# A change to a kernel

A Trainium2 kernel in raw Bass. Each change is traced through the code before it is run; then its result is given, and at the end why.

## The inputs

From the reference program:

~~~python
kernel_name = 'mk_prb_d1_jaxref_r8_0198f3'
~~~

The reference program's inputs, by name, type and shape:

~~~text
L0_attn_x: float32 [8, 512, 128]
L0_attn_Wq: float32 [128, 128]
L0_attn_bq: float32 [128]
L0_attn_Wk: float32 [128, 128]
L0_attn_bk: float32 [128]
L0_attn_Wv: float32 [128, 128]
L0_attn_bv: float32 [128]
L0_attn_Wo: float32 [128, 128]
L0_attn_bo: float32 [128]
L0_attn_attn_scale: float32 [1]
L0_ffn_Wr: float32 [128, 8]
L0_ffn_W1: float32 [8, 128, 512]
L0_ffn_b1: float32 [8, 512]
L0_ffn_W2: float32 [8, 512, 128]
L0_ffn_b2: float32 [8, 128]
L0_ffn_fw1: float32 [128, 512]
L0_ffn_fb1: float32 [512]
L0_ffn_fw2: float32 [512, 128]
L0_ffn_fb2: float32 [128]
~~~

## The kernel

This version passes the check below. Parts that the changes do not touch are left out, as marked.

~~~python
from contextlib import ExitStack
import concourse.bass as bass
from concourse import mybir
ALU = mybir.AluOpType
ACT = mybir.ActivationFunctionType
AX = mybir.AxisListType
F32 = mybir.dt.float32
BF16 = mybir.dt.bfloat16
I32 = mybir.dt.int32
P = 128
B, T = 8, 512
TOK = B * T
# ... lines 13 to 15 left out
G = 4
W = 32
CHUNK = 64
F = 512
FC = F // P
E, TOPK = 8, 2
CAP = max(int(1.25 * (1024 * TOPK / E)), 4)
SLOTS = E * CAP
ST = [(0, P), (P, P), (2 * P, CAP - 2 * P)]
# ... lines 25 to 30 left out
SROWS = QROWS + 2
# ... lines 32 to 43 left out
def moe_attention_kernel(nc, x, Wq, bq, Wk, bk, Wv, bv, Wo, bo, attn_scale,
# ... lines 45 to 54 left out
    with ctx:
        def sb(name, shape, dt=F32, c=ctx):
            return c.enter_context(nc.sbuf_tensor(name, shape, dt))
        def banks(name, n, c, dt=F32):
            return c.enter_context(nc.psum_tensor(name, [P, n, 512], dt))
# ... lines 60 to 65 left out
        ident = sb("ident", [P, P])
# ... lines 67 to 74 left out
        NBR = E * FC + FC + 2
# ... lines 76 to 87 left out
        fw2_s = sb("fw2_s", [P, FC, P], c=c1)
        hfb = sb("hfb", [P, FC, T], c=c1)
# ... lines 90 to 122 left out
        pt = banks("pt", 1, c1)
        pq = banks("pq", 2, c1)
        pl = banks("pl", 1, c1)
        ph = banks("ph", 2, c1)
        pw = banks("pw", 1, c1)
        py = banks("py", 1, c1)
# ... lines 129 to 171 left out
        s_xtc = sem("xgT_ready")
        s_h2 = sem("expert_h_in_psum")
        s_g2 = sem("expert_gelu_done")
# ... lines 175 to 188 left out
        B1C, FB1C, BQC, BKC = 0, E * FC, E * FC + FC, E * FC + FC + 1
        NG1 = 4
        with c1, nc.Block() as block:
            @block.sync
            def _(sp):
                sp.sem_inc(s_st[0], 1)
                sp.sem_inc(s_st[1], 1)
                for c in range(4):
# ... lines 197 to 199 left out
                    if c == 0:
                        for n, w in enumerate((Wq, Wk, Wv, Wo)):
                            sp.dma_start(wn[:, n, :], w).then_inc(s_wn, 16)
                        sp.dma_start(brows[0:E * FC, :], b1.rearrange("e (c p) -> (e c) p", p=P)).then_inc(s_rows, 16)
                        sp.dma_start(brows[FB1C:FB1C + FC, :], fb1.rearrange("(c p) -> c p", p=P)).then_inc(s_rows, 16)
# ... lines 205 to 216 left out
                for half in range(2):
                    sp.dma_start(xg_d.rearrange("(a p n) c -> a p (n c)", a=2, p=P)[half],
# ... lines 219 to 241 left out
            def _(pool):
                ch = Count(s_c0)
                pool.sem_inc(s_xnc, 1)
                ch.inc(pool.memset(ident[:, :], 0.0))
# ... lines 246 to 252 left out
                pool.affine_select(out=ident[:, :], in_=ident[:, :], compare_op=ALU.not_equal, fill=1.0,
# ... lines 254 to 256 left out
                for lo, base, step, channel, fill in ((CHUNK, -CHUNK, 0, 1, 0.0), (CHUNK, CHUNK, 1, -1, 0.0),
                                                      (0, 0, 1, -1, 0.0), (0, CHUNK - 1, 0, -1, HUGE)):
                    half = keep_min[:, lo:lo + CHUNK]
                    ch.inc(pool.affine_select(out=half, in_=half, compare_op=ALU.is_ge, fill=fill, base=base,
# ... lines 261 to 292 left out
            def _(dve):
# ... lines 294 to 347 left out
                def fallback_out(m):
                    dve.wait_ge(s_y, m + 1)
                    dve.tensor_tensor(yfb_all[:, m * TPB:(m + 1) * TPB, :] if isinstance(m, int)
                                      else yfb_all[:, bass.ds(m * TPB, TPB), :],
                                      py[:, 0, :].rearrange("p (j c) -> p j c", c=P),
# ... lines 353 to 403 left out
                for e in range(E):
# ... lines 405 to 411 left out
                    step(dve.scalar_tensor_tensor(out=ovf[:, :], in0=rank[:, :], scalar=float(CAP),
                                                  in1=elig[:, a, :], op0=ALU.is_gt, op1=ALU.mult))
                    step(dve.tensor_tensor(fb, fb, ovf[:, :], ALU.max))
                    step(dve.tensor_scalar(slotk[:, :, e], rank[:, :], float(e * CAP - 1), None, ALU.add))
# ... lines 416 to 426 left out
            def _(act):
                act.wait_ge(s_wt, 1)
                act.activation(wT[:, :, :], pq[:, 0, :].rearrange("p (w c) -> p w c", c=P), ACT.Copy).then_inc(s_wtc, 1)
                act.wait_ge(s_wt, 2)
                act.activation(bT[:, :], pl[:, 0, 0:NBR], ACT.Copy).then_inc(s_wtc, 1)
                for c, bank in enumerate((pq[:, 1, :], ph[:, 0, :], ph[:, 1, :])):
                    act.wait_ge(s_wt, 3 + c)
                    n = min(512, NBC - c * 512)
                    act.activation(bc[:, c * 512:c * 512 + n], bank[:, 0:n], ACT.Copy).then_inc(s_wtc, 1)
                act.sem_inc(s_g, 1)
                act.wait_ge(s_wtc, 5)
                act.sem_inc(s_wtc, 1)
                with act.Fori(0, B // 2) as i:
                    for k in range(2):
                        n = 2 * i + k
                        act.wait_ge(s_tr, n + 2)
                        act.wait_ge(s_st[k], 48 * i + 1)
                        act.activation(xnT[:, k, :], pt[:, 0, :], ACT.Copy).then_inc(s_xnT, 1)
                        for m in range(2):
                            act.wait_ge(s_qs, 2 * n + m + 2)
                            act.activation(parts[:, k, m, 0, :], qs[:, m, :], ACT.Copy).then_inc(s_p1, 1)
                        for m in range(2):
                            act.wait_ge(s_r1, 2 * n + m + 1)
                            act.activation(parts[:, k, m, 1, :], rem[:, m, :], ACT.Copy).then_inc(s_p2, 1)
                        for c in range(FC):
                            act.wait_ge(s_h, FC * n + c + 1)
                            act.activation(hfb[:, c, :], ph[:, c % 2, :], ACT.Gelu,
                                           bias=bT[:, FB1C + c:FB1C + c + 1]).then_inc(s_g, 1)
                act.wait_ge(s_z, 1)
                act.activation(pr[:, :, :], tmp[:, :, :], ACT.Exp).then_inc(s_e, 1)
            @block.tensor
            def _(pe):
                pe.sem_inc(s_tr, 1)
                pe.wait_ge(s_const, 6)
                pe.wait_ge(s_wn, 64)
                for w in range(4):
                    mm = pe.transpose(pq[:, 0, w * P:(w + 1) * P], wn[:, w, :], ident[:, :])
                mm.then_inc(s_wt, 1)
                pe.wait_ge(s_rows, 16 * 9)
                pe.transpose(pl[:, 0, 0:NBR], brows[:, :], ident[0:NBR, 0:NBR]).then_inc(s_wt, 1)
                for c, bank in enumerate((pq[:, 1, :], ph[:, 0, :], ph[:, 1, :])):
                    n = min(512, NBC - c * 512)
                    pe.matmul(bank[:, 0:n], ones_row[:, :], bcrow[:, c * 512:c * 512 + n],
                              start=True, stop=True).then_inc(s_wt, 1)
                pe.wait_ge(s_wl, 16)
                pe.wait_ge(s_wtc, NG1 + 2)
                pe.wait_ge(b_w, 32)
                def fb_first(n, k):
                    for c in range(FC):
                        pe.wait_ge(s_g, FC * n + max(c - 1, 0) + 1)
                        pe.matmul(ph[:, c % 2, :], fw1_s[:, c * P:(c + 1) * P], xnT[:, k % 2, :],
                                  start=True, stop=True).then_inc(s_h, 1)
                def fb_second(m, tiles):
                    if 0 in tiles:
                        pe.wait_ge(s_g, FC * m + FC + 1)
                        pe.wait_ge(s_yc, m + 1)
                    for t in tiles:
                        for c in range(FC):
                            mm = pe.matmul(py[:, 0, t * P:(t + 1) * P], hfb[:, c, t * P:(t + 1) * P],
                                           fw2_s[:, c, :], start=(c == 0), stop=(c == FC - 1))
                    if TPB - 1 in tiles:
                        mm.then_inc(s_y, 1)
                def batch(n, k, first=False):
                    pe.wait_ge(s_xn, n + 1)
                    for j in range(TPB):
                        mm = pe.transpose(pt[:, 0, j * P:(j + 1) * P], xn_s[:, k % 2, j, :], ident[:, :])
                    mm.then_inc(s_tr, 1)
                    if not first:
                        fb_second(n - 1, (0, 1))
                    pe.wait_ge(s_xnT, n + 1)
                    pe.wait_ge(s_qs, 2 * n + 1)
                    for m in range(2):
                        pe.matmul(pq[:, m, :], wT[:, m, :], xnT[:, k % 2, :], start=True, stop=True).then_inc(s_qk, 1)
                    pe.wait_ge(s_lc, n + 1)
                    for j in range(TPB):
                        mm = pe.matmul(pl[:, 0, j * E:(j + 1) * E], xnT[:, k % 2, j * P:(j + 1) * P], wr_s[:, :],
                                       start=True, stop=True)
                    mm.then_inc(s_lg, 1)
                    if not first:
                        fb_second(n - 1, (2, 3))
                    fb_first(n, k)
                batch(0, 0, first=True)
                with pe.Fori(0, B // 2 - 1) as i:
                    for k in (1, 2):
                        batch(2 * i + k, k)
                batch(B - 1, 1)
                fb_second(B - 1, range(TPB))
                for e in range(E):
                    a = e % 2
                    pe.wait_ge(s_el, e + 1)
                    pe.matmul(pw[:, 0, 0:NT], ones_bf[:, :], escan[:, a, :], start=True, stop=False)
# ... lines 518 to 523 stand in the diff
        w2_s = sb("w2_s", [P, 2, FC, P], c=cm)
        xg_s = sb("xg_s", [P, 2, 3, P], c=cm)
        xgT = sb("xgT", [P, 2, CAP], c=cm)
        y_s = sb("y_s", [P, 2, 3, P], c=cm)
        hide = sb("hide", [P, P], BF16, c=cm)
        ident_bf = sb("ident_bf", [P, P], BF16, c=cm)
        blkmax = sb("blkmax", [P, 2, H * 10], c=cm)
        cp = sb("cp", [P, 2, 8, P], BF16, c=cm)
        half = sb("half", [P, 2, HS, 8, P // 2], BF16, c=cm)
        quarter = sb("quarter", [P, HS, 8, P // 4], BF16, c=cm)
        eighth = sb("eighth", [P, HS, 8, P // 8], BF16, c=cm)
# ... lines 535 to 544 stand in the diff
        b_cp = sem("b_odd_slot_copied")
        b_h = sem("b_odd_slot_halved")
        b_q = sem("b_odd_maxima_steps")
        b_n = sem("b_negated_maxima")
        b_hi = sem("b_shift_high")
        b_sh = sem("b_shift_ready")
        b_t = sem("b_shift_in_psum")
        b_tc = sem("b_shiftT_ready")
        b_st = [sem(f"b_shift_stored{i}") for i in range(2)]
        def slot_pieces(s):
            out, at = [], 0
            for h in range(H):
                for qt in range(TPB):
                    done, n = 0, TPB - qt
                    while done < n:
                        g = at // 8
                        m = min(n - done, 4 - at % 4)
                        if g == s:
                            out.append((h, qt, qt + done, m, at % 8))
                        at += m
                        done += m
            return out
        with cm, nc.Block() as block:
            @block.sync
            def _(sp):
                def next_qk(p, k):
                    sp.wait_ge(b_s, p * NS + NS)
                    sp.sem_inc(s_pass, 1)
                    load_qk(sp, B - 1 - p, 1 - k, b_ld[1 - k])
                HB = B // 4
                with sp.Fori(1, HB) as i:
                    for k in range(2):
                        next_qk(2 * i + k, k)
                sp.wait_ge(s_sc, 16 * TOPK * NT)
                with sp.Fori(0, HB) as i:
                    for k in range(2):
                        next_qk(B // 2 + 2 * i + k, k)
                        for j in range(2):
                            e = 2 * (2 * i + k) + j
                            sp.wait_ge(s_y2, e + 1)
                            sp.sem_inc(s_pass, 1)
                            sp.dma_start(w1_s[:, j, :], W1.rearrange("e d f -> (e d) f")[bass.ds(e * P, P), :]).then_inc(s_we[j], 16)
                            sp.dma_start(w2_s[:, j, :, :],
                                         W2.rearrange("e f d -> (e f) d")[bass.ds(e * F, F), :].rearrange("(c p) n -> p c n", p=P)).then_inc(s_we[j], 16)
                            sp.dma_start(xg_s[:, j, 0:2, :],
                                         xg_d[bass.ds(e * CAP, 2 * P), :].rearrange("(s p) c -> p s c", p=P)).then_inc(s_we[j], 16)
                            sp.dma_start(xg_s[0:CAP - 2 * P, j, 2, :],
                                         xg_d[bass.ds(e * CAP + 2 * P, CAP - 2 * P), :]).then_inc(s_we[j], 16)
            @block.gpsimd
            def _(pool):
                ch = Count(s_c1)
                pool.sem_inc(s_yst, 2)
                ch.inc(pool.memset(hide[:, :], 0.0))
                ch.inc(pool.memset(ident_bf[:, :], 0.0))
                ch.wait(pool)
                pool.affine_select(out=ident_bf[:, :], in_=ident_bf[:, :], compare_op=ALU.not_equal, fill=1.0,
                                   base=0, pattern=[[-1, P]], channel_multiplier=1).then_inc(b_c, 1)
                for lo, base, step, channel, fill in ((0, 0, -1, 1, MASKED), (0, CHUNK - 1, 0, -1, MASKED),
                                                      (CHUNK, -CHUNK, -1, 1, MASKED), (CHUNK, -CHUNK, 0, 1, 0.0)):
                    half = hide[:, lo:lo + CHUNK]
                    ch.inc(pool.affine_select(out=half, in_=half, compare_op=ALU.is_ge, fill=fill, base=base,
                                              pattern=[[step, CHUNK]], channel_multiplier=channel))
                    ch.wait(pool)
                pool.sem_inc(b_c, 1)
                for t in range(NT):
                    for a in range(TOPK):
                        pool.indirect_dma_start(
                            out=xg_d[:, :], out_offset=bass.IndirectOffsetOnAxis(ap=idx[:, a, t:t + 1], axis=0),
                            in_=xn_all[:, t, :], in_offset=None,
                            bounds_check=SLOTS - 1, oob_is_err=False).then_inc(s_sc, 16)
                with pool.Fori(0, E // 2) as i:
                    for k in range(2):
                        e = 2 * i + k
                        pool.wait_ge(s_y2c, e + 2)
                        pool.dma_start(y_d[bass.ds(e * CAP, 2 * P), :].rearrange("(s p) c -> p s c", p=P),
                                       y_s[:, k, 0:2, :]).then_inc(s_ys[k], 16)
                        pool.dma_start(y_d[bass.ds(e * CAP + 2 * P, CAP - 2 * P), :],
                                       y_s[0:CAP - 2 * P, k, 2, :]).then_inc(s_ys[k], 16)
                        pool.wait_ge(s_ys[k], 32 * i + 32)
# ... lines 624 to 630 stand in the diff
                dve.sem_inc(s_y2c, 1)
                def odd_maxima(n, k, h, step):
                    dve.wait_ge(b_q, 3 * (2 * n + h) + step + 1)
                    if step == 0:
                        dve.wait_ge(b_h, 2 * HS * n + HS * (h + 1) + 2)
                        dve.tensor_tensor(quarter[:, :, :, :], half[:, h, :, :, 0:P // 4], half[:, h, :, :, P // 4:],
                                          ALU.max).then_inc(b_q, 1)
                    elif step == 1:
                        dve.tensor_tensor(eighth[:, :, :, :], quarter[:, :, :, 0:P // 8], quarter[:, :, :, P // 8:],
                                          ALU.max).then_inc(b_q, 1)
# ... lines 641 to 666 stand in the diff
                        ins = dve.tensor_reduce(negm[:, :, qt], v[:, :, at:at + TPB - qt], AX.X, ALU.max, negate=True)
                        at += TPB - qt
                        ins.then_inc(b_n, 1)
                    dve.wait_ge(b_n, TPB * n + TPB)
                    dve.wait_ge(b_t, n + 1)
                    dve.tensor_copy(shift[:, 0, :, :], negm[:, :, :]).then_inc(b_hi, 1)
                    dve.wait_ge(b_hi, n + 1)
                    dve.tensor_tensor(shift[:, 1, :, :], negm[:, :, :], shift[:, 0, :, :], ALU.subtract).then_inc(b_sh, 1)
                def expert_out(e, j):
                    dve.wait_ge(s_y2, e + 3)
                    dve.wait_ge(s_yst, e + 1)
                    dve.tensor_tensor(y_s[:, j, 0:2, :], py[:, 0, 0:2 * P].rearrange("p (s c) -> p s c", c=P),
                                      bc[:, bass.ds(e * P, P)].unsqueeze(1).to_broadcast([P, 2, P]), ALU.add)
                    dve.tensor_tensor(y_s[0:CAP - 2 * P, j, 2, :], py[0:CAP - 2 * P, 0, 2 * P:3 * P],
                                      bc[0:CAP - 2 * P, bass.ds(e * P, P)], ALU.add).then_inc(s_y2c, 1)
                with dve.Fori(0, B // 4) as i:
                    for k in range(2):
                        n = 2 * i + k
                        maxima(n, k, {})
# ... lines 686 to 693 stand in the diff
                act.sem_inc(b_cp, 1)
                act.sem_inc(s_g2, 1)
                act.sem_inc(b_st[0], 1)
# ... lines 697 to 713 stand in the diff
                        n = 2 * i + k
                        for s in range(1, NS, 2):
                            copy_odd(n, s)
                        act.wait_ge(b_st[k], 16 * i + 1)
                        shift_rows(n, k, i)
                with act.Fori(0, B // 4) as i:
                    for k in range(2):
                        n = 2 * i + k
                        for s in range(NS):
                            j, o = s // (NS // 2), s % (NS // 2)
                            if s % 2:
# ... lines 725 to 731 stand in the diff
                        shift_rows(B // 2 + n, k, i)
                for k in range(2):
                    act.wait_ge(b_st[k], 16 * (B // 2) + 1)
            @block.tensor
            def _(pe):
                pe.sem_inc(b_s, 2 * NS)
                pe.sem_inc(b_t, 1)
                pe.sem_inc(s_y2, 2)
                pe.wait_ge(b_c, 2)
                def scores(n, k, s):
# ... lines 742 to 754 stand in the diff
                    mm.then_inc(b_s, 1)
                def batch_maxima(n, k, i, between):
                    pe.wait_ge(b_ld[1 - k], 16 * 18 * (i + 1))
                    for s in range(NS):
                        scores(n, k, s)
                        for piece in between.get(s, ()):
# ... lines 761 to 784 stand in the diff
                                       w2_s[:, j, c, :], start=(c == 0), stop=(c == FC - 1))
                    if s == len(ST) - 1 and h == 1:
                        mm.then_inc(s_y2, 1)
                with pe.Fori(0, B // 4) as i:
                    for k in range(2):
                        n = 2 * i + k
                        batch_maxima(n, k, i, {})
                with pe.Fori(0, B // 4) as i:
                    for k in range(2):
                        n = 2 * i + k
                        between = {}
                        for j in range(2):
                            e, o = 2 * n + j, 10 * j
                            between.setdefault(o, []).append(lambda e=e, j=j: ex_turn(e, j, n))
                            for c in range(FC):
                                between.setdefault(o + 1 + c, []).append(lambda e=e, j=j, c=c: ex_first(e, j, c))
# ... lines 801 to 807 stand in the diff
        pb = sb("pb", [P, RING, UNIT], c=c2)
        o_raw = sb("o_raw", [P, 2, T], c=c2)
        rd = sb("rd", [P, 2, TPB, G], c=c2)
        oq = sb("oq", [P, 2, TPB, H, D], c=c2)
        oT = sb("oT", [P, T], c=c2)
        idx_s = sb("idx_s", [P, 2, TOPK, TPB], I32, c=c2)
        acc = sb("acc", [P, 2, TPB, P], c=c2)
        acc2 = sb("acc2", [P, 2, TPB, P], c=c2)
        res = sb("res", [P, 2, TPB, P], c=c2)
        ps = banks("ps", 4, c2)
        po = banks("po", 2, c2)
        pv = banks("pv", 1, c2)
        px = banks("px", 1, c2)
        a_v = sem("v_in_psum")
        a_vc = sem("v_ready")
        a_s = sem("scores_in_psum")
        a_e = sem("probs_ready")
        a_m = sem("probs_masked")
        a_pv = sem("pv_done")
        a_oc = sem("o_raw_ready")
        a_t = sem("o_transposed")
        a_rd = sem("recip_ready")
        a_oq = sem("o_normalised")
        a_ot = sem("oT_in_psum")
        a_otc = sem("oT_ready")
        a_op = sem("attn_in_psum")
        a_g = [sem(f"gathered{i}") for i in range(2)]
        a_pc = sem("pool_chain")
        a_acc = sem("rest_summed")
        a_res = sem("result_ready")
        a_ost = sem("results_stored")
        a_out = [sem(f"out_stored{i}") for i in range(2)]
        NU = 5
        NGR = H // G
        UB = NU * NGR
        PRE = [(0, g) for g in range(NGR)]
        BODY = [(k, g) for k in (1, 2) for g in range(NGR)]
        LAST = [(1, g) for g in range(NGR)]
        def ring(at):
            k, g, u = at
            return (k * UB + g * NU + u) % RING
        def pieces(u):
            if u < 2:
                return [(2 * u + a, 3, a * 512, 512) for a in range(2)]
            if u < 4:
                return [x for a in range(2) for x in ((2 * (u - 2) + a, 2, a * 512, 384),
                                                       (2 * (u - 2) + a, 0, a * 512 + 384, 128))]
            return [(a, 1, a * 256, 256) for a in range(4)]
        with c2, nc.Block() as block:
            @block.sync
            def _(sp):
                def shifts(n, k):
                    sp.dma_start(qT[QROWS:SROWS, k, :, :],
                                 sh_d.rearrange("b (a r) t -> (b a) (r t)", a=2)[bass.ds(2 * n, 2), :].rearrange("a (h t) -> a h t", h=H)).then_inc(a_ld[k], 16)
                for k in range(2):
                    shifts(k, k)
                with sp.Fori(1, B // 2) as i:
                    for k in range(2):
                        n = 2 * i + k
                        sp.wait_ge(a_s, n * UB + UB)
                        sp.sem_inc(s_pass, 1)
                        sp.wait_ge(a_v, n + 1)
                        sp.sem_inc(s_pass, 1)
                        load_qk(sp, n, k, a_ld[k])
                        shifts(n, k)
                        sp.dma_start(xT2[:, k, :], xnT_d[:, bass.ds(n * T, T)]).then_inc(a_ld[k], 16)
            @block.gpsimd
            def _(pool):
                pool.sem_inc(a_ost, 2)
                STEPS = 8
                def rest(i, k):
                    n, slot = 2 * i + k, k % 2
                    tiles = bass.ds(n * TPB, TPB)
                    ch = Count(a_pc, n * STEPS)
                    def step(ins):
                        ch.inc(ins)
                        ch.wait(pool)
                    def wb(a):
                        return wgt[:, a, tiles].unsqueeze(2).to_broadcast([P, TPB, P])
                    step(pool.tensor_copy(idx_s[:, slot, :, :], idx[:, :, tiles]))
# ... lines 888 to 1010 left out
            def _(pe):
# ... lines 1012 to 1015 left out
                def project_v(i, k):
                    pe.wait_ge(a_res, 2 * i + k + 1)
                    for j in range(TPB):
                        mm = pe.matmul(pv[:, 0, j * P:(j + 1) * P], xT2[:, k % 2, j * P:(j + 1) * P], wT[:, 2, :],
                                       start=True, stop=True)
                    mm.then_inc(a_v, 1)
                def scores(i, k, g, u):
                    pe.wait_ge(a_e, (2 * i + k) * UB + g * NU + u + 1)
                    s = 2 * ((g * NU + u) % 2)
                    for a, kt, c0, nq in pieces(u):
                        h = g * G + a
                        o = ps[:, s + c0 // 512, c0 % 512:c0 % 512 + nq]
                        mm = pe.matmul(o, kT[0:SROWS, k % 2, h, kt * P:(kt + 1) * P], qT[0:SROWS, k % 2, h, 0:nq],
                                       start=(c0 % 512 == 0), stop=True, skip_group_check=True)
                    mm.then_inc(a_s, 1)
                def weighted(i, k, g, kt):
# ... lines 1032 to 1037 left out
                    for u in us:
                        for a, t, c0, nq in pieces(u):
                            if t == kt:
                                mm = pe.matmul(po[W * a:W * (a + 1), g % 2, 0:nq], v_s[:, k % 2, kt, g * G + a, :],
                                               pb[:, ring((k, g, u)), c0:c0 + nq], start=(kt == 3), stop=(kt == 1),
                                               skip_group_check=True)
                        if kt != 2:
                            mm.then_inc(a_pv, 1)
                def transposes(i, k, g):
# ... lines 1047 to 1049 left out
                    for j in range(TPB):
                        mm = pe.transpose(px[:, 0, j * P:(j + 1) * P], o_raw[:, g % 2, j * P:(j + 1) * P], ident[:, :])
                    mm.then_inc(a_t, 1)
                def transpose_out(i, k):
# ... lines 1054 to 1056 left out
                    for j in range(TPB):
                        mm = pe.transpose(pv[:, 0, j * P:(j + 1) * P],
                                          oq[:, k % 2, j, :, :].rearrange("p h d -> p (h d)"), ident[:, :])
                    mm.then_inc(a_ot, 1)
                def project_out(i, k):
                    pe.wait_ge(a_otc, 2 * i + k + 2)
                    for j in range(TPB):
                        mm = pe.matmul(pv[:, 0, j * P:(j + 1) * P], oT[:, j * P:(j + 1) * P], wT[:, 3, :],
                                       start=True, stop=True)
                    mm.then_inc(a_op, 1)
# ... lines 1067 to 1101 left out
def kernel(**inputs):
# ... lines 1103 to 1108 left out
    for name in _INS:
        a = _np.ascontiguousarray(inputs[name])
        arrays[f"in_{name}_dram"] = a
        args.append(nc.dram_tensor(f"in_{name}_dram", a.shape, _mybir.dt.from_np(a.dtype), kind="ExternalInput").ap())
    for i, (shape, dtype) in enumerate(_OUTS):
        dt = _mybir.dt.from_np(_np.dtype(dtype))
        args.append(nc.dram_tensor(f"out_{i}_dram", shape, dt, kind="ExternalOutput").ap())
# ... lines 1116 to 1118 left out
~~~

## The check

Each version is built for the chip and then run in the instruction-level simulator with its race detector on. The run must end, and the outputs must be finite and agree with the reference within bounds. A version can fail by a data race, a semaphore race, a deadlock, NaN or inf, wrong values, a read of memory that it has not written, or a refusal by the build. The simulator fills memory that was never written with NaN and refuses most reads of bytes that still belong to an earlier tile. The race detector takes semaphore waits and drains, with what follows from them, as order. Queue order serves between TensorE's matmuls and transposes, except in the row-tile case below; on another engine it does not order a compute instruction's write after an earlier compute instruction's read, whatever the distance. It also counts as data races, when nothing orders them, two engines on one PSUM bank and 32-partition quadrant, reads included; two matmuls from different row tiles of one tiling mode into one bank and quadrant; and two Pool instructions in which different Q7 cores both read or both write the same 16 partitions, the cores being counted from each operand's start partition. A wait on an engine's compute instruction covers its earlier compute instructions. Most reads of SBUF or PSUM bytes last written under another tensor's name are refused, padding included.

## Change 1, to the kernel above

~~~diff
--- before.py
+++ after.py
@@ -518,6 +518,8 @@
                     pe.matmul(pw[:, 0, 0:NT], after_bf[:, :], elig[:, a, :], start=False, stop=True).then_inc(s_rk, 1)
         NS = H * 10 // 8
         HS = NS // 4
+        def slot_bank(s):
+            return 4 if s % 2 else 2 * (s // 2 % 2)
         cm = ExitStack()
         hT = sb("hT", [P, 2, FC, CAP], c=cm)
         w1_s = sb("w1_s", [P, 2, F], c=cm)
@@ -535,10 +537,10 @@
         negm = sb("negm", [P, H, TPB], c=cm)
         shift = sb("shift", [P, 2, H, TPB], BF16, c=cm)
         shT = sb("shT", [P, 2, P], BF16, c=cm)
-        pm = banks("pm", 4, cm)
-        ph = banks("ph2", 2, cm)
+        pm = banks("pm", 6, cm)
+        ph = banks("ph2", 1, cm)
         py = banks("py2", 1, cm)
-        pt2 = banks("pt2", 1, cm)
+        py_shift = py[:, 0, 3 * P:3 * P + P // 2].bitcast(BF16)
         b_c = sem("b_consts")
         b_s = sem("b_scores_in_psum")
         b_m = sem("b_block_maxima")
@@ -624,7 +626,7 @@
                         pool.sem_inc(s_yst, 1)
             @block.vector
             def _(dve):
-                dve.sem_inc(b_m, 1)
+                dve.sem_inc(b_m, 2)
                 dve.sem_inc(b_q, 1)
                 dve.sem_inc(b_h, 2)
                 dve.sem_inc(b_sh, 1)
@@ -641,26 +643,30 @@
                     else:
                         odd = blkmax[:, k, :].rearrange("p (t o b) -> p t o b", o=2, b=8)[:, HS * h:HS * (h + 1), 1, :]
                         dve.tensor_reduce(odd, eighth[:, :, :, :], AX.X, ALU.max).then_inc(b_q, 1)
+                def halve(n, j):
+                    dve.wait_ge(b_cp, 2 * HS * n + j + 2)
+                    dve.tensor_tensor(half[:, j // HS, j % HS, :, :], cp[:, j % 2, :, 0:P // 2],
+                                      cp[:, j % 2, :, P // 2:], ALU.max).then_inc(b_h, 1)
                 def maxima(n, k, extra):
                     for s in range(NS):
                         if s % 2 == 0:
                             dve.wait_ge(b_s, 2 * NS + n * NS + s + 1)
                             dve.tensor_reduce(blkmax[:, k, s * 8:s * 8 + 8],
-                                              pm[:, 0:2, :].rearrange("p a (b c) -> p (a b) c", c=P),
+                                              pm[:, slot_bank(s):slot_bank(s) + 2, :].rearrange("p a (b c) -> p (a b) c", c=P),
                                               AX.X, ALU.max).then_inc(b_m, 1)
-                        else:
-                            j = s // 2
-                            dve.wait_ge(b_cp, 2 * HS * n + j + 2)
-                            dve.tensor_tensor(half[:, j // HS, j % HS, :, :], cp[:, j % 2, :, 0:P // 2],
-                                              cp[:, j % 2, :, P // 2:], ALU.max).then_inc(b_h, 1)
-                        if s in (11, 13, 15):
-                            odd_maxima(n, k, 0, (s - 11) // 2)
+                            if s >= 2:
+                                halve(n, s // 2 - 1)
+                        if s in (12, 14, 16):
+                            odd_maxima(n, k, 0, (s - 12) // 2)
                         if s in extra:
                             extra[s]()
+                    halve(n, NS // 2 - 1)
                     for step in range(3):
                         odd_maxima(n, k, 1, step)
+                    if NS in extra:
+                        extra[NS]()
                     dve.wait_ge(b_q, 6 * n + 7)
-                    dve.wait_ge(b_m, (n + 1) * (NS // 2) + 1)
+                    dve.wait_ge(b_m, (n + 1) * (NS // 2) + 2)
                     dve.wait_ge(b_sh, n + 1)
                     v, at = blkmax[:, k, :].rearrange("p (h b) -> p h b", h=H), 0
                     for qt in range(TPB):
@@ -686,8 +692,8 @@
                 with dve.Fori(0, B // 4) as i:
                     for k in range(2):
                         n = 2 * i + k
-                        maxima(B // 2 + n, k, {10: lambda: expert_out(2 * n, 0)})
-                        expert_out(2 * n + 1, 1)
+                        maxima(B // 2 + n, k, {10: lambda: expert_out(2 * n, 0),
+                                               NS: lambda: expert_out(2 * n + 1, 1)})
             @block.scalar
             def _(act):
                 act.sem_inc(b_tc, 1)
@@ -697,17 +703,17 @@
                 act.sem_inc(b_st[1], 1)
                 def shift_rows(n, k, i):
                     act.wait_ge(b_t, n + 2)
-                    act.activation(shT[:, k, :], pt2[:, 0, 0:P // 2].bitcast(BF16), ACT.Copy).then_inc(b_tc, 1)
+                    act.activation(shT[:, k, :], py_shift, ACT.Copy).then_inc(b_tc, 1)
                     act.wait_ge(b_tc, n + 2)
                     act.dma_start(sh_d.rearrange("b r t -> (b r) t")[bass.ds((B - 1 - n) * P, P), :], shT[:, k, :]).then_inc(b_st[k], 16)
                 def copy_odd(n, s):
                     act.wait_ge(b_s, 2 * NS + n * NS + s + 1)
                     act.wait_ge(b_h, 2 * HS * n + s // 2 + 1)
                     act.activation(cp[:, (s // 2) % 2, :, :],
-                                   pm[:, 2:4, :].rearrange("p a (b c) -> p (a b) c", c=P), ACT.Copy).then_inc(b_cp, 1)
+                                   pm[:, 4:6, :].rearrange("p a (b c) -> p (a b) c", c=P), ACT.Copy).then_inc(b_cp, 1)
                 def gelu(e, j, c):
                     act.wait_ge(s_h2, FC * e + c + 1)
-                    act.activation(hT[:, j, c, :], ph[:, c % 2, 0:CAP], ACT.Gelu,
+                    act.activation(hT[:, j, c, :], ph[:, 0, 0:CAP], ACT.Gelu,
                                    bias=bT[:, bass.ds(B1C + e * FC + c, 1)]).then_inc(s_g2, 1)
                 with act.Fori(0, B // 4) as i:
                     for k in range(2):
@@ -725,7 +731,7 @@
                                 copy_odd(B // 2 + n, s)
                             if o == 0:
                                 act.wait_ge(s_xt, 2 * n + j + 1)
-                                act.activation(xgT[:, j, :], pt2[:, 0, 0:CAP], ACT.Copy).then_inc(s_xtc, 1)
+                                act.activation(xgT[:, j, :], ph[:, 0, 0:CAP], ACT.Copy).then_inc(s_xtc, 1)
                             if 1 <= o <= FC:
                                 gelu(2 * n + j, j, o - 1)
                         act.wait_ge(b_st[k], 16 * (B // 4) + 16 * i + 1)
@@ -742,13 +748,13 @@
                     pe.wait_ge(b_cp if s % 2 else b_m, n * (NS // 2) + s // 2 + 1)
                     fresh = set()
                     for h, qt, kt, m, at in slot_pieces(s):
-                        bank, c0 = 2 * (s % 2) + at // 4, (at % 4) * P
+                        bank, c0 = slot_bank(s) + at // 4, (at % 4) * P
                         pe.matmul(pm[:, bank, c0:c0 + m * P], qT[0:QROWS, 1 - k, h, qt * P:(qt + 1) * P],
                                   kT[0:QROWS, 1 - k, h, kt * P:(kt + m) * P],
                                   start=bank not in fresh, stop=False, skip_group_check=True)
                         fresh.add(bank)
                     for h, qt, kt, m, at in slot_pieces(s):
-                        bank, c0 = 2 * (s % 2) + at // 4, (at % 4) * P
+                        bank, c0 = slot_bank(s) + at // 4, (at % 4) * P
                         if kt == qt:
                             mm = pe.matmul(pm[:, bank, c0:c0 + P], ident_bf[:, :], hide[:, :],
                                            start=False, stop=True, skip_group_check=True)
@@ -761,24 +767,25 @@
                             piece()
                     pe.wait_ge(b_sh, n + 2)
                     pe.wait_ge(b_tc, n + 1)
-                    pe.transpose(pt2[:, 0, 0:P // 2].bitcast(BF16), shift[:, :, :, :].rearrange("p a h q -> p (a h q)"),
+                    pe.transpose(py_shift, shift[:, :, :, :].rearrange("p a h q -> p (a h q)"),
                                  ident_bf[:, :]).then_inc(b_t, 1)
                 def ex_turn(e, j, i):
                     pe.wait_ge(s_we[j], 64 * i + 64)
-                    pe.wait_ge(b_tc, B // 2 + i + 1)
+                    pe.wait_ge(s_g2, FC * e + 1)
                     for s, (s0, n) in enumerate(ST):
-                        mm = pe.transpose(pt2[:, 0, s0:s0 + n], xg_s[0:n, j, s, :], ident[0:n, 0:n])
+                        mm = pe.transpose(ph[:, 0, s0:s0 + n], xg_s[0:n, j, s, :], ident[0:n, 0:n])
                     mm.then_inc(s_xt, 1)
                 def ex_first(e, j, c):
                     if c == 0:
                         pe.wait_ge(s_xtc, e + 1)
-                    pe.wait_ge(s_g2, FC * e + max(c - 1, 0) + 1)
-                    pe.matmul(ph[:, c % 2, 0:CAP], w1_s[:, j, c * P:(c + 1) * P], xgT[:, j, :],
+                    pe.wait_ge(s_g2, FC * e + c + 1)
+                    pe.matmul(ph[:, 0, 0:CAP], w1_s[:, j, c * P:(c + 1) * P], xgT[:, j, :],
                               start=True, stop=True).then_inc(s_h2, 1)
-                def ex_second(e, j, s, h):
+                def ex_second(e, j, s, h, n):
                     if s == 0:
                         pe.wait_ge(s_g2, FC * e + FC // 2 * (h + 1) + 1)
                         pe.wait_ge(s_y2c, e + 1)
+                        pe.wait_ge(b_tc, B // 2 + n + 1)
                     s0, n = ST[s]
                     for c in range(FC // 2 * h, FC // 2 * (h + 1)):
                         mm = pe.matmul(py[0:n, 0, s * P:(s + 1) * P], hT[:, j, c, s0:s0 + n],
@@ -801,7 +808,7 @@
                             for s in range(len(ST)):
                                 for h in range(2):
                                     at = min(o + 5 + 2 * s + h, o + 9)
-                                    between.setdefault(at, []).append(lambda e=e, j=j, s=s, h=h: ex_second(e, j, s, h))
+                                    between.setdefault(at, []).append(lambda e=e, j=j, s=s, h=h: ex_second(e, j, s, h, n))
                         batch_maxima(B // 2 + n, k, i + B // 4, between)
         c12.close()
         c2 = ExitStack()
~~~

### Trace

1. Hunks in order.
 - `slot_bank(s)`: even slots alternate between banks 0-1 and 2-3, odd slots take bank 4 (and 5).
 - PSUM: `pm` 4→6 banks, `ph2` 2→1, `py2` stays 1, `pt2` is gone; `py_shift` aliases py columns 384:448.
 - `b_m` is seeded with 2 instead of 1.
 - DVE: `halve(n, j)` runs one slot later; `odd_maxima` for half 0 moves to s = 12, 14, 16; `extra[NS]` is new; the `b_m` end wait becomes +2.
 - DVE loop: the second `expert_out` becomes `extra[NS]`.
 - ACT: `shT` is copied from `py_shift`, `copy_odd` reads pm 4:6, `gelu` and the xgT copy read `ph[:, 0]`.
 - PE: score banks, shift transpose target, `ex_turn` into ph, `ex_first` waits, `ex_second` gains a `b_tc` wait and argument `n`.

2. Constants. `between` reaches o+9 = 19, and `shift` [P, 2, H, TPB] is transposed as 128 columns, so H = 16, NS = 20, HS = 5. PSUM banks: 6+1+1 = 8, against 4+2+1+1 = 8 before. The total is unchanged at eight, so the space check closes.

3. Even slots. With m = 10n + s//2, PE waits `b_m >= m + 1`; with seed 2 this means m-1 reductions are complete, that is through m-2.
 - s=0: m=0, banks 0-1, threshold 1, met by the seed.
 - s=2: m=1, banks 2-3, threshold 2, met by the seed.
 - s=4: m=2, banks 0-1, threshold 3: reduction 0, the reader of those banks, is done.
 - s=18: m=9, banks 2-3, reduction 7 (s=14, banks 2-3) is done.
 - Next batch s=0: m=10, banks 0-1, needs reduction 8 (s=16, 16//2%2 = 0, banks 0-1).

 Ten even slots per batch keep the parity. DVE reads `slot_bank(s):slot_bank(s) + 2` after `b_s >= 40 + 20n + s + 1`. The end wait `(n + 1) * (NS // 2) + 2` counts the seed of 2 plus all even-slot reductions, so the even slots of blkmax are complete before `negm`. Only DVE increments `b_m`.

4. Odd slots. PE writes banks 4 and 5 after `b_cp >= 10n + s//2 + 1` (seed 1), hence after the previous odd copy. ACT reads `pm[:, 4:6, :]`, the same pair as `slot_bank` odd plus `at // 4`. The two reader engines never share a bank: DVE has 0-3, ACT 4-5. In `scores`, `fresh` still gives each bank one start=True, and that bank was drained beforehand, so clearing its bits harms no open group.

5. Does postponing `halve` break cp or half? `halve(n, j)` waits `b_cp >= 10n + j + 2`: seed plus copies through j. Copy g waits `b_h >= g + 1` with seed 2: halves through g-2, which frees `cp[:, g % 2]`. By s=12 halves 0..5 are issued, and step 0 for half 0 needs `b_h >= 10n + 7`, halves 0..4. `halve(n, 9)` precedes half 1, which needs 10n + 12, all ten. The next batch's writes into `half[:, 0]` follow `dve.wait_ge(b_q, 6 * n + 7)`, which covers the earlier reads. The write-after-read, which DVE order alone would not settle, closes on that wait.

6. Could the later halves deadlock? DVE at s=2j+2 needs PE slot 2j+2, whose predecessor scores(2j+1) needs copies through j-1, which need halves through j-3, run at DVE s=2j-4. That is behind the front. With `extra[10]`: DVE blocks on `s_y2 >= 2n + 3`, incremented in PE slot 9's pieces. PE reaches slot 9 with copies 0..3; copy 3 needs halve 1, run at s=4. Later, ACT's copy at s=13 (j=6) needs halve 4, which sits before `extra[10]` in the s=10 trip. Scores(14), m=7, needs reduction 5, also the s=10 one and before the extra. No cycle appears.

7. The new single ph bank. For expert e:
 - `ex_turn` waits `s_g2 >= 4e + 1`: seed (`act.sem_inc(s_g2, 1)`) plus all gelus of earlier experts, the last readers of ph. e=0 passes on the seed; e=7 needs 29 = 1 + 28.
 - The ACT copy `ph[:, 0, 0:CAP]` waits `s_xt >= e + 1`; transposes cover columns 0:128, 128:256, 256:320 = CAP, on all 128 partitions.
 - `ex_first` c=0 waits `s_xtc >= e + 1`, so that copy has finished before the overwrite. Each c waits `s_g2 >= 4e + c + 1`, so gelu c-1 has read.

 PE write and ACT read alternate in one bank. Progress: PE slot o+1+c waits for gelu c-1, which gelu's own call `gelu(2n + j, j, o - 1)` puts in ACT slot o+c. The copies before it need: for j=0, copies 1 and 3 want halves no later than the previous batch's 9; for j=1, copies 11 and 13 want halves 3 and 4. All precede any DVE block on later PE work. The tightened wait costs overlap only.

8. py shared between expert output and shift. `py_shift` is columns 384:448 of fp32, 128 bf16 columns, 4-byte aligned, unit step and even count, which the Trainium skill's PSUM page says places every element of a 2-byte transpose correctly. `ex_second` writes 0:384 only. Does the transpose, which also clears the bank's bits, hit an open accumulation? Order in PE: s=0 h=0 in slot o+5, h=1 in o+6; s=1 in o+7 and o+8; s=2 both in o+9, so each (s) group finishes before the next start, and the shift transpose follows slot 19's pieces. None is open.

9. Collisions on the py bank. PE shift transpose of batch N = 4 + n waits `b_sh >= N + 2`; the increment comes from DVE after `extra[NS]`, so both `expert_out` reads precede it. It also waits `b_tc >= N + 1`, so the previous ACT copy is done. ACT reads after `b_t >= N + 2`. The next `ex_second` s=0 waits `b_tc >= B // 2 + n + 1` = N + 1: seed plus copies of batches 0..N-1. For n=0 that is 5 = 1 + 4, closing over from the first loop; for n=3 it is 8. DVE's next py read waits `s_y2`, raised after that PE wait. Thus ACT and DVE never read py together. Within a batch, `ex_second` for e=2n+1 waits `s_y2c >= 2n + 2`, after `expert_out(2n)`.

10. Does moving `expert_out(2n+1)` before the shift make a cycle? It waits `s_y2 >= 2n + 4`, raised in PE slot 19's pieces, before PE's `b_sh` wait. PE's slot-16 wait needs gelu 3 from ACT slot 14; slot-15 needs `expert_out(2n)`. Scores(19) needs copies through 8, hence halve 6, run at DVE s=14. `s_yst >= 2n + 2` has seed 2, so stores through 2n-1 suffice, and the pool's waits `s_y2c >= e + 2` for those were met earlier. Had the call stayed after `maxima`, the py transpose would conflict; here it does not.

11. Names and closures. The added lambda `ex_second(e, j, s, h, n)` reads n of the enclosing `_(pe)`, and `batch_maxima` runs it in the same trip, so n is current. In `ex_second` the parameter is used in the wait before `s0, n = ST[s]` rebinds it. The DVE lambdas are likewise called within `maxima`, and `NS in extra` is false for `{}`. All printed `pt2` uses are replaced; a few unrelated lines are left out.

12. Other waits that left with the diff: the `b_tc` wait in `ex_turn` guarded `pt2` only; xg_s is guarded by `s_we`. The rewrite of `xgT[:, j]` by ACT follows `s_xt` of e, which covers the earlier `ex_first(e-2)` reads on PE. hT is rewritten after `s_h2`, covering `ex_second(e-2)`. These hold.

13. Weighing. No fault was met. The riskiest new access is the shift transpose into the expert output's bank; it is closed by `b_sh` following `extra[NS]` on DVE, and by `pe.wait_ge(b_tc, B // 2 + n + 1)` for the return. The forecast is that the version runs to its end with the same values.

Verdict before the run: it passes the check (chance of passing: 88 in 100).

### Result

The version passed the check.

## Why change 1 passed

A near version failed with a data race:

~~~text
PsumBankConflict: PSUM bank conflict (core 0): PE WRITE(py2) and the earlier DVE READ(py2) both use PSUM bank 7, partitions 0-31, and nothing orders them: the earlier instruction is DVE instruction #412 and engine PE is only synchronized with DVE instructions through #411.
Prior Instruction I-2241 : DVE TensorTensor out=[dt.float32@y_s_set+384:[[768, 128], [1, 256]]] in=[dt.float32@py2_set:[[512, 128], [1, 256]], dt.float32@bc_set:R[DVE_tmp_2246][[1409, 128], [0, 2], [1, 128]]] op=AluOpType.add 
[cut]
~~~

From that version to this one:

~~~diff
--- before.py
+++ after.py
@@ -664,4 +664,6 @@
                     for step in range(3):
                         odd_maxima(n, k, 1, step)
+                    if NS in extra:
+                        extra[NS]()
                     dve.wait_ge(b_q, 6 * n + 7)
                     dve.wait_ge(b_m, (n + 1) * (NS // 2) + 2)
@@ -691,6 +693,6 @@
                     for k in range(2):
                         n = 2 * i + k
-                        maxima(B // 2 + n, k, {10: lambda: expert_out(2 * n, 0)})
-                        expert_out(2 * n + 1, 1)
+                        maxima(B // 2 + n, k, {10: lambda: expert_out(2 * n, 0),
+                                               NS: lambda: expert_out(2 * n + 1, 1)})
             @block.scalar
             def _(act):
@@ -780,8 +782,9 @@
                     pe.matmul(ph[:, 0, 0:CAP], w1_s[:, j, c * P:(c + 1) * P], xgT[:, j, :],
                               start=True, stop=True).then_inc(s_h2, 1)
-                def ex_second(e, j, s, h):
+                def ex_second(e, j, s, h, n):
                     if s == 0:
                         pe.wait_ge(s_g2, FC * e + FC // 2 * (h + 1) + 1)
                         pe.wait_ge(s_y2c, e + 1)
+                        pe.wait_ge(b_tc, B // 2 + n + 1)
                     s0, n = ST[s]
                     for c in range(FC // 2 * h, FC // 2 * (h + 1)):
@@ -806,5 +809,5 @@
                                 for h in range(2):
                                     at = min(o + 5 + 2 * s + h, o + 9)
-                                    between.setdefault(at, []).append(lambda e=e, j=j, s=s, h=h: ex_second(e, j, s, h))
+                                    between.setdefault(at, []).append(lambda e=e, j=j, s=s, h=h: ex_second(e, j, s, h, n))
                         batch_maxima(B // 2 + n, k, i + B // 4, between)
         c12.close()
~~~

After this change bank 7 holds both the expert output that DVE reads and the bf16 shift transpose, `py_shift`, that PE writes. Different columns of one bank do not help: by the Trainium skill's PSUM page, two engines on the same bank and quadrant collide whatever the bytes.

PE's transpose waits `b_sh >= n + 2`. That count includes the batch's own subtract into `shift[:, 1, :, :]`, and a wait on a DVE instruction covers the earlier ones only. `if NS in extra: extra[NS]()` places `expert_out(2 * n + 1, 1)` before that subtract, so the wait covers its reads.

In the near version the call came after `maxima`. The message's read fits its first add: the output starts at `y_s_set+384`, the second slot, and covers 256 columns. PE was synchronised through DVE #411, likely the subtract, while the read was #412. The unnamed PE write is likely the shift transpose, since `ex_second` waits `s_y2c` before it writes.

The return direction holds as well: the next write by `ex_second` waits `b_tc >= B // 2 + n + 1`. Its printed `s_g2` wait also follows gelus that ACT issues after the earlier `shift_rows`, so the first two hunks decide this fault. The simulator pass says nothing of timing or results on a chip.

The trace in hindsight. The forecast was right. Steps 9 and 10 decided it: step 9 orders the transpose after both expert reads by `b_sh`, and step 10 states that with the call left after `maxima` "the py transpose would conflict", which the near version's message shows. Recounted: NS = 20, HS = 5, the `b_m` thresholds, `b_tc` 5 at n = 0 and 8 at n = 3, and the halves each copy needs. The pass settles the doubts of steps 6, 7 and 10 about a cycle, in the simulator. Step 11 notes left-out lines, but nothing rests on them.

To carry over. When two uses are merged into one PSUM bank, check that the wait before each new writer covers the other engine's last read of that bank, since disjoint columns do not separate them.
